# A change to a kernel

A Trainium2 kernel in raw Bass. Each change is traced through the code before it is run; then its result is given, and at the end why.

## The inputs

From the reference program:

~~~python
kernel_name = 'mk_prb_d1_jaxref_r8_a2012c'
_drawn_inputs = setup_inputs
def setup_inputs(seed: int=0):
    np.random.seed(seed)
    _w = jnp.asarray
    def _L0_attn_setup():
        import jax, jax.numpy as jnp
        import numpy as np
        NUM_HEADS = 16
        EPS = 1e-06
        def _phi(x):
            return jax.nn.elu(x) + 1.0
        key = jax.random.key(seed)
        ks = jax.random.split(key, 5)
        B, L, D = (4, 1024, 128)
        scale = 0.02
        return {'x': jax.random.normal(ks[0], (B, L, D), dtype=jnp.float32), 'Wq': jax.random.normal(ks[1], (D, D), dtype=jnp.float32) * scale, 'Wk': jax.random.normal(ks[2], (D, D), dtype=jnp.float32) * scale, 'Wv': jax.random.normal(ks[3], (D, D), dtype=jnp.float32) * scale, 'Wo': jax.random.normal(ks[4], (D, D), dtype=jnp.float32) * scale}
    _L0_attn_in = _L0_attn_setup()
    def _L0_ffn_setup():
        import jax, jax.numpy as jnp
        import numpy as np
        B, S, D, H, O, E, K = (4, 256, 128, 256, 128, 8, 2)
        key = jax.random.key(seed)
        ks = jax.random.split(key, 8)
        x = jax.random.normal(ks[0], (B, S, D), dtype=jnp.float32)
        gate_w = jax.random.uniform(ks[1], (E, D), dtype=jnp.float32, minval=-1, maxval=1) * np.sqrt(6.0 / D)
        gate_b = jnp.zeros((E,), dtype=jnp.float32)
        w1 = jax.random.uniform(ks[2], (E, D, H), dtype=jnp.float32, minval=-1, maxval=1) * np.sqrt(6.0 / D)
        b1 = jnp.zeros((E, H), dtype=jnp.float32)
        w2 = jax.random.uniform(ks[3], (E, H, O), dtype=jnp.float32, minval=-1, maxval=1) * np.sqrt(6.0 / H)
        b2 = jnp.zeros((E, O), dtype=jnp.float32)
        return {'x': x, 'gate_w': gate_w, 'gate_b': gate_b, 'w1': w1, 'b1': b1, 'w2': w2, 'b2': b2}
    _L0_ffn_in = _L0_ffn_setup()
    _d = {'L0_attn_x': _L0_attn_in['x'], 'L0_attn_Wq': _L0_attn_in['Wq'], 'L0_attn_Wk': _L0_attn_in['Wk'], 'L0_attn_Wv': _L0_attn_in['Wv'], 'L0_attn_Wo': _L0_attn_in['Wo'], 'L0_ffn_gate_w': _L0_ffn_in['gate_w'], 'L0_ffn_gate_b': _L0_ffn_in['gate_b'], 'L0_ffn_w1': _L0_ffn_in['w1'], 'L0_ffn_b1': _L0_ffn_in['b1'], 'L0_ffn_w2': _L0_ffn_in['w2'], 'L0_ffn_b2': _L0_ffn_in['b2']}
    _x0 = _d['L0_attn_x']
    _d['L0_attn_x'] = jax.random.normal(jax.random.fold_in(jax.random.key(seed), 1), (8, 256, 128), dtype=_x0.dtype)
    del _x0
    return _d
def setup_inputs(seed=0):
    import zlib
    import numpy as np
    out = dict(_drawn_inputs(seed))
    spreads = {'L0_ffn_gate_b': (0.0, 0.1), 'L0_ffn_b1': (0.0, 0.1), 'L0_ffn_b2': (0.0, 0.1)}
    factors = {'L0_attn_Wq': 8.0, 'L0_attn_Wk': 8.0, 'L0_attn_Wv': 8.0, 'L0_attn_Wo': 8.0}
    for name, (base, spread) in spreads.items():
        noise = np.random.default_rng([zlib.crc32(name.encode()), seed]).standard_normal(out[name].shape)
        drawn = base * np.exp(spread * noise) if base else spread * noise
        out[name] = jnp.asarray(drawn.astype(out[name].dtype))
    for name, factor in factors.items():
        out[name] = (out[name] * factor).astype(out[name].dtype)
    return out
~~~

## The kernel

This version passes the check below. Parts that the changes do not touch are left out, as marked.

~~~python
from contextlib import ExitStack
import numpy as np
import concourse.bass as bass
from concourse import mybir
F32 = mybir.dt.float32
BF16 = mybir.dt.bfloat16
U32 = mybir.dt.uint32
I32 = mybir.dt.int32
ALU = mybir.AluOpType
ACT = mybir.ActivationFunctionType
AX_X = mybir.AxisListType.X
P = 128
# ... lines 13 to 17 left out
PAIRS = [(1, 4), (1, 2), (2, 3), (0, 3), (0, 7), (0, 2), (0, 4), (3, 4), (4, 7), (2, 7), (2, 4), (4, 6), (5, 6), (2, 6),
         (0, 6), (6, 7), (3, 6), (1, 6), (1, 7), (1, 3), (0, 1), (1, 5), (2, 5), (3, 5), (3, 7), (5, 7), (0, 5), (4, 5)]
NP = len(PAIRS)
def visits_bound(tiles):
    meets = [[len({e for c in PAIRS[a:b + 1] for e in c}) for b in range(NP)] for a in range(NP)]
    best = [meets[0][b] for b in range(NP)]
    best = [max(meets[a][b] for a in range(b + 1)) for b in range(NP)]
    bounds = [max(best)]
    for _ in range(tiles - 1):
        best = [max(best[a] + meets[a][b] for a in range(b + 1)) for b in range(NP)]
        bounds.append(max(best))
# ... lines 29 to 35 stand in the diff
    visits = visits_bound(T)[-1]
    def every(v):
        return np.broadcast_to(np.asarray(v, dtype=np.float32), (D, len(v)))
    tokens = np.arange(T)
    parts = [
        (rows[:, None] < rows[None, :]).astype(np.float32),
        (head[:, None] == head[None, :]).astype(np.float32),
        (head[:, None] == np.arange(HEADS)[None, :]).astype(np.float32),
        every([pair_key(i, j) for i, j in PAIRS]),
        every(np.arange(E) + BIAS_OF_KEY),
        ((tokens // 2)[None, :] * (2 * P) + rows[:, None] * 2 + (tokens % 2)[None, :]).astype(np.float32),
        np.array([[float(e in c) for c in PAIRS] for e in expert_of], dtype=np.float32),
        (tile_of * P)[:, None].astype(np.float32),
# ... lines 49 to 62 stand in the diff
    T = B * S // P
    NBLK = T // 4
    BW = 4 * P
    R = S // P
    KV = 2 * D
    KVG = KV + E
# ... lines 69 to 76 stand in the diff
    NH, NHP, NYP, NW = 4, 3, 3, 6
    assert D == P and R == 2 and NBLK == 4 and E == 8 and NP == E * (E - 1) // 2
    assert sorted_dram.shape == (T * P, ROW)
    PARTS = [(0, 2), (2, 4), (4, 8), (8, 12), (12, 16)]
    NORM_DVE = [[0, 1], [], [], [], []]
    NORM_ACT = [[], [2, 3], [4, 5, 6], [8, 9], [12, 13]]
    NORM_POOL = [[], [], [7], [10, 11], [14, 15]]
    EARLY, LATE = slice(0, 8), slice(8, T)
# ... lines 85 to 90 stand in the diff
    sorted_view = sorted_dram.rearrange("(s p) c -> p s c", p=P)
    with ExitStack() as ctx:
        def sb(name, shape, dt=F32):
            return ctx.enter_context(nc.sbuf_tensor(name, shape, dt))
        def sem(name):
            return ctx.enter_context(nc.semaphore(name))
        x_tok = sb("x_tok", [P, T, D])
        xrow = sb("xrow", [P, T, ROW])
        xT = sb("xT", [P, T * P])
        ident_t = sb("ident", [P, P])
        cst = sb("cst", list(consts.shape))
# ... lines 102 to 111 stand in the diff
        before_bf = sb("before_bf", [P, P], BF16)
        eps = sb("eps", [P, 1])
        warm = sb("warm", [P, 2])
        stats = sb("stats", [P, T, 6])
# ... lines 116 to 123 left out
        vext = sb("vext", [P, T, NV])
        kv = sb("kv", [P, B, NV])
# ... lines 126 to 130 left out
        logits = sb("logits", [P, T, E])
# ... lines 132 to 135 left out
        of_pair = sb("of_pair", [P, T, NP], BF16)
        shifted = sb("shifted", [P, T, 8])
        expd = sb("expd", [P, T, 8])
        expsum = sb("expsum", [P, T])
        rexpsum = sb("rexpsum", [P, T])
        gate2 = sb("gate2", [P, T, TOP])
# ... lines 142 to 148 stand in the diff
        slot = sb("slot", [P, T], U32)
        ends_in = sb("ends_in", [P, NP])
        overlap = sb("overlap", [P, NP])
        meets = sb("meets", [P, NP])
# ... lines 153 to 165 stand in the diff
        expert_keys = cst[:, at[3]:at[4]]
        token_no = cst[:, at[4]:at[5]]
        in_pair = cst[:, at[5]:at[6]]
        tile_from = cst[:, at[6]:at[7]]
# ... lines 170 to 176 stand in the diff
        q_ps = [banks[:, i, :] for i in (2, 4, 2, 7)]
        vg_four = [banks[:, i:i + 2, 0:R * (D + E)].rearrange("p b (r n) -> p b r n", r=R) for i in (2, 6, 2, 6)]
# ... lines 179 to 188 stand in the diff
        xsT_ps = [banks[:, n % 2, :] for n in range(len(XGROUPS))]
        h_ps = [banks[:, 2 + i, 0:KC * P] for i in range(NHP)]
        y_ps = [banks[:, i, 0:D] for i in (6, 5, 7)]
        x_in = [sem(f"x_in{i}") for i in range(len(PARTS))]
# ... lines 193 to 199 stand in the diff
        w2_in = sem("w2_in")
        w1_in = [sem(f"w1_in{i}") for i in range(NW)]
        eps_set = sem("eps_set")
        ones_set = sem("ones_set")
        rows_set = sem("rows_set")
# ... lines 205 to 239 left out
        gated_done = sem("gated_done")
        row_done = sem("row_done")
        shift_dve_done = sem("shift_dve_done")
        exp_dve_done = sem("exp_dve_done")
# ... lines 244 to 252 stand in the diff
        table_done = sem("table_done")
        k_done = sem("k_done")
        kexp_done = sem("kexp_done")
        v_done = sem("v_done")
# ... lines 257 to 265 left out
        att_done = sem("att_done")
        attT_done = sem("attT_done")
        attT_copied = sem("attT_copied")
# ... lines 269 to 272 left out
        xs_in = [sem(f"xs_in{i}") for i in range(len(XGROUPS))]
        xsT_done = sem("xsT_done")
        xsT_act = sem("xsT_act")
        xsT_dve = sem("xsT_dve")
        token_done = sem("token_done")
        l1_done = sem("l1_done")
        h_done = sem("h_done")
        l2_done = sem("l2_done")
        acc_done = sem("acc_done")
# ... lines 282 to 285 left out
        def blk_tiles(k):
            return slice(4 * k, 4 * k + 4)
# ... lines 288 to 294 left out
            return sum(t >= a for a, _ in PAIR_GROUPS)
        def group_of_visit(i):
            return sum(min(i // 2, T - 1) >= a for a, _ in XGROUPS) - 1
        def offsets_of(engine, row, i, top):
# ... lines 299 to 305 stand in the diff
                a, b = PARTS[i]
                sp.dma_start(x_tok[:, a:b, :].rearrange("p (b r) d -> p b r d", r=R),
                             x_view[:, a // R:b // R]).then_inc(x_in[i], 16)
            for i in range(len(PARTS)):
                load_x(i)
            sp.dma_start(cst[:], consts).then_inc(consts_in, 16)
# ... lines 312 to 318 stand in the diff
                sp.dma_start(out_view[:, 2 * k:2 * k + 2],
                             res[:, blk_tiles(k), :].rearrange("p (b r) d -> p b r d", r=R)).then_inc(base_out, 16)
            def load_rows(n):
                a, b = XGROUPS[n]
                sp.dma_start(xs[:, a * ROW:b * ROW].rearrange("p (s c) -> p s c", c=ROW), sorted_view[:, a:b, :]
                             ).then_inc(xs_in[n], 16)
# ... lines 325 to 331 stand in the diff
                load_w1(i, woffs[i])
            sp.wait_ge(dispatched, 16 * T)
            for n in range(len(XGROUPS)):
                load_rows(n)
            for k in range(NBLK):
                store_base(k)
            for i in range(NW, NI):
                if i % LOADS == 0:
                    woffs = offsets_of(mybir.EngineType.SP, 0, i, W_TOP)
                load_w1(i, woffs[i % LOADS])
            sp.wait_ge(out_written, 16 * T)
        @block.gpsimd
        def _(pool):
# ... lines 345 to 348 left out
            def normalise(i):
# ... lines 350 to 353 left out
                nc.gpsimd.tensor_tensor(xrow[:, ts, 0:D], x_tok[:, ts, :], mean_var[:, ts, 0:1].to_broadcast(many),
                                        ALU.subtract).then_inc(centred, 1)
                pool.wait_ge(centred, i - 1)
                nc.gpsimd.tensor_tensor(xrow[:, ts, 0:D], xrow[:, ts, 0:D], rstd[:, ts].unsqueeze(2).to_broadcast(many),
                                        ALU.mult).then_inc(xn_pool_done, len(NORM_POOL[i]))
            def shift():
                pool.wait_ge(top_done, EARLY.stop)
                nc.gpsimd.tensor_tensor(shifted[:, EARLY, :], top8[:, EARLY, :],
                                        top8[:, EARLY, 0:1].to_broadcast([P, 8, 8]), ALU.subtract).then_inc(shift_done, 1)
            def gate_values():
                pool.wait_ge(rexpsum_done, 1)
                nc.gpsimd.tensor_tensor(gate2[:, EARLY, :], expd[:, EARLY, 0:TOP],
                                        rexpsum[:, EARLY].unsqueeze(2).to_broadcast([P, 8, TOP]), ALU.mult
                                        ).then_inc(gate2_done, 1)
                pool.wait_ge(gate2_done, 1)
                pool.wait_ge(chosen_done, 1)
                nc.gpsimd.tensor_tensor(gated[:, EARLY], chosen[:, EARLY],
                                        gate2[:, EARLY, :].unsqueeze(3).to_broadcast([P, 8, TOP, E]), ALU.mult
                                        ).then_inc(gated_done, 1)
# ... lines 373 to 385 stand in the diff
                by_dve, by_act, by_pool = normalised(parts_with(t) - 1)
                pool.wait_ge(slot_done, 1 if g == 0 else 2)
                if g < 2:
# ... lines 389 to 395 stand in the diff
                nc.gpsimd.indirect_dma_start(
                    out=sorted_dram, out_offset=bass.IndirectOffsetOnAxis(ap=slot[:, t:t + 1], axis=0),
                    in_=xrow[:, t, :], in_offset=None).then_inc(dispatched, 16)
            def token_numbers(n):
                a, b = XGROUPS[n]
# ... lines 401 to 406 stand in the diff
                    pool.wait_ge(base_out, 16 * NBLK)
                pool.wait_ge(acc_done, BOUND[s])
                nc.gpsimd.indirect_dma_start(
                    out=out_rows, out_offset=bass.IndirectOffsetOnAxis(ap=token[:, s:s + 1], axis=0),
                    in_=acc[:, s * D:(s + 1) * D], in_offset=None, compute_op=ALU.add).then_inc(out_written, 16)
            nc.gpsimd.memset(vext[:, :, D:NV], 1.0).then_inc(vext_set, 1)
# ... lines 413 to 416 left out
            shift()
            gate_values()
            for t in range(T):
                dispatch(t)
# ... lines 421 to 426 stand in the diff
        def _(act):
            nc.scalar.dma_start(ident_t[:], ident_in_dram).then_inc(ident_in, 16)
            nc.scalar.dma_start(wkvg_f[:], wkvg).then_inc(wkvg_in, 16)
            act.wait_ge(eps_set, 1)
# ... lines 431 to 437 left out
            def normalise(i):
                for t in NORM_ACT[i]:
                    act.wait_ge(offset_done, i)
                    nc.scalar.activation(xrow[:, t, 0:D], x_tok[:, t, :], ACT.Identity, bias=offset[:, t:t + 1],
                                         scale=rstd[:, t:t + 1]).then_inc(xn_act_done, 1)
            def copy_xT(i):
                act.wait_ge(xT_done, i + 1)
                cols = xT[:, part_cols(i)]
                nc.scalar.copy(cols, xT_ps[i][:, 0:cols.shape[1]]).then_inc(xT_copied, 1)
            def exp_gates(half):
                if half == 0:
                    act.wait_ge(shift_done, 1)
                    nc.scalar.activation(expd[:, EARLY, :], shifted[:, EARLY, :], ACT.Exp).then_inc(exp_done, 1)
                else:
                    act.wait_ge(shift_dve_done, 1)
                    nc.scalar.activation(expd[:, LATE, :], shifted[:, LATE, :], ACT.Exp).then_inc(exp_dve_done, 1)
            def copy_v(b):
                act.wait_ge(logits_done, b // 2 + 1)
                nc.scalar.copy(vext[:, R * b:R * b + R, 0:D], vg_four[b // 2][:, b % 2, :, 0:D]).then_inc(v_done, 1)
            def exp_k(k):
                act.wait_ge(k_done, k + 1)
                nc.scalar.activation(kf[:, blk_tiles(k), :], k_ps[k], ACT.Exp).then_inc(kexp_done, 1)
                nc.scalar.activation(k_relu[:, blk_tiles(k), :], k_ps[k], ACT.Relu).then_inc(kexp_done, 1)
            def exp_q(k):
                act.wait_ge(q_done, k + 1)
                nc.scalar.activation(qf[:, blk_cols(k)], q_ps[k], ACT.Exp).then_inc(qexp_done, 1)
                nc.scalar.activation(q_relu[:, blk_cols(k)], q_ps[k], ACT.Relu).then_inc(qexp_done, 1)
# ... lines 465 to 473 stand in the diff
                nc.scalar.copy(xsT[:, a * P:b * P], xsT_ps[n][:, 0:(b - a) * P]).then_inc(xsT_act, 1)
            def relu(i):
                act.wait_ge(l1_done, i + 1)
                if i >= NH:
                    act.wait_ge(l2_done, i - NH + 1)
                for c in range(KC):
                    nc.scalar.activation(h[:, i % NH, c, :], h_ps[i % NHP][:, c * P:(c + 1) * P], ACT.Relu,
                                         bias=w1_now[:, i % NW, H + c:H + c + 1]).then_inc(h_done, 1)
# ... lines 482 to 506 left out
            exp_gates(1)
            exp_k(2)
            exp_q(1)
            exp_k(3)
# ... lines 511 to 517 stand in the diff
            for i in range(NI):
                relu(i)
                if i == 2:
                    copy_xsT(2)
                if i == 14:
                    copy_xsT(4)
        @block.vector
        def _(dve):
            def statistics(i, half=None):
                a, b = PARTS[i]
                if half is not None:
                    a, b = a + 2 * half, a + 2 * half + 2
# ... lines 530 to 544 left out
            def normalise(i):
                dve.wait_ge(rstd_done, i + 1)
                for t in NORM_DVE[i]:
                    nc.vector.tensor_scalar(xrow[:, t, 0:D], x_tok[:, t, :], mean_var[:, t, 0:1], rstd[:, t:t + 1],
                                            ALU.subtract, ALU.mult).then_inc(xn_done, 1)
            def take_logits(q):
# ... lines 551 to 553 left out
                nc.vector.tensor_tensor(logits[:, blk_tiles(q), :].rearrange("p (b r) e -> p b r e", r=R),
                                        vg_four[q][:, :, :, D:D + E],
                                        gate_bias[:].unsqueeze(1).unsqueeze(1).to_broadcast([P, 2, R, E]), ALU.add
# ... lines 557 to 564 left out
            def find_pair(g):
                ts = slice(*PAIR_GROUPS[g])
                many = [P, ts.stop - ts.start, NP]
# ... lines 568 to 570 left out
                nc.vector.tensor_scalar(idxk[:, ts, :], idx8[:, ts, 0:TOP], float(BIAS_OF_KEY), None, ALU.add
# ... lines 572 to 578 left out
            def choose(half):
                ts = LATE if half else EARLY
                dve.wait_ge(idxk_done, pairs_known(ts.stop - 1))
                nc.vector.tensor_tensor(chosen[:, ts], expert_keys.unsqueeze(1).unsqueeze(1).to_broadcast([P, 8, TOP, E]),
                                        idxk[:, ts, :].unsqueeze(3).to_broadcast([P, 8, TOP, E]), ALU.is_equal
                                        ).then_inc(chosen_done, 1)
            def pair_starts():
# ... lines 586 to 588 left out
                nc.vector.tensor_tensor_scan(start_of[:, 1:NP + 1], ones[:, 0:NP], rank_ps[:, T, :], 0.0,
                                             ALU.mult, ALU.add).then_inc(start_done, 1)
            def places(n, ts):
                many = [P, ts.stop - ts.start, NP]
                dve.wait_ge(start_done, 1)
                nc.vector.tensor_tensor(placed[:, ts, :], rank_ps[:, ts, :],
                                        start_of[:, 0:NP].unsqueeze(1).to_broadcast(many), ALU.add
# ... lines 596 to 601 left out
                with nc.allow_low_precision(reason="a row's number"):
                    nc.vector.reduce_sum(slot[:, ts], picked[:, ts, :], AX_X).then_inc(slot_done, 1)
            def visits():
                dve.wait_ge(start_done, 1)
                nc.vector.tensor_scalar(ends_in[:], start_of[:, 1:NP + 1], tile_to, None, ALU.min
                                        ).then_inc(table_step, 1)
                dve.wait_ge(table_step, 1)
                nc.vector.scalar_tensor_tensor(out=overlap[:], in0=start_of[:, 0:NP], scalar=tile_from, in1=ends_in[:],
# ... lines 610 to 615 left out
            def order_visits():
# ... lines 617 to 619 left out
                nc.vector.tensor_scalar(is_visit[:], visit_no, order[:], visited[:], ALU.is_equal, ALU.mult
                                        ).then_inc(table_step, 1)
            def keep_table():
                dve.wait_ge(table_made, 1)
                nc.vector.tensor_scalar(table[:], table_ps, nowhere, None, ALU.add).then_inc(table_done, 1)
            def late_shift():
                dve.wait_ge(top_done, T)
                nc.vector.tensor_tensor(shifted[:, LATE, :], top8[:, LATE, :], top8[:, LATE, 0:1].to_broadcast([P, 8, 8]),
                                        ALU.subtract).then_inc(shift_dve_done, 1)
            def shares():
                dve.wait_ge(exp_done, 1)
                nc.vector.reduce_sum(expsum[:, EARLY], expd[:, EARLY, :], AX_X).then_inc(expsum_done, 1)
                dve.wait_ge(expsum_done, 1)
                nc.vector.reciprocal(rexpsum[:, EARLY], expsum[:, EARLY]).then_inc(rexpsum_done, 1)
            def late_gates():
                dve.wait_ge(exp_dve_done, 1)
                nc.vector.reduce_sum(expsum[:, LATE], expd[:, LATE, :], AX_X).then_inc(gate_step, 1)
                dve.wait_ge(gate_step, 1)
                nc.vector.reciprocal(rexpsum[:, LATE], expsum[:, LATE]).then_inc(gate_step, 1)
                dve.wait_ge(gate_step, 2)
                nc.vector.tensor_tensor(gate2[:, LATE, :], expd[:, LATE, 0:TOP],
                                        rexpsum[:, LATE].unsqueeze(2).to_broadcast([P, 8, TOP]), ALU.mult
                                        ).then_inc(gate_step, 1)
                dve.wait_ge(gate_step, 3)
                dve.wait_ge(chosen_done, 2)
                nc.vector.tensor_tensor(gated[:, LATE], chosen[:, LATE],
                                        gate2[:, LATE, :].unsqueeze(3).to_broadcast([P, 8, TOP, E]), ALU.mult
                                        ).then_inc(gate_step, 1)
# ... lines 648 to 655 stand in the diff
                nc.vector.scalar_tensor_tensor(out=kf[:, ts, :], in0=kf[:, ts, :], scalar=1.0, in1=k_relu[:, ts, :],
                                               op0=ALU.min, op1=ALU.add).then_inc(kf_done, 1)
            def finish_q(k):
                dve.wait_ge(qexp_done, 2 * k + 2)
                nc.vector.scalar_tensor_tensor(out=qf[:, blk_cols(k)], in0=qf[:, blk_cols(k)], scalar=1.0,
                                               in1=q_relu[:, blk_cols(k)], op0=ALU.min, op1=ALU.add).then_inc(qf_done, 1)
            def mask_kv(k):
                dve.wait_ge(kv_done, k + 1)
                nc.vector.tensor_tensor(kv[:, 2 * k:2 * k + 2, :],
                                        kv_ps[k].rearrange("p (b n) -> p b n", b=2)[:, :, 0:NV],
                                        kv_mask.unsqueeze(1).to_broadcast([P, 2, NV]), ALU.mult
                                        ).then_inc(kvmask_done, 1)
            def divide(k):
                ts = blk_tiles(k)
                four = num_ps[k][:, :, 0:2 * NV].rearrange("p b (r n) -> p b r n", r=2)
                dve.wait_ge(num_done, k + 1)
                nc.vector.tensor_scalar(den[:, ts, :].rearrange("p (b r) h -> p b r h", r=2), four[:, :, :, D:NV],
                                        DEN_EPS, None, ALU.add).then_inc(den_done, 1)
# ... lines 674 to 676 left out
                for b in range(2):
                    tb = slice(4 * k + 2 * b, 4 * k + 2 * b + 2)
                    nc.vector.tensor_tensor(
# ... lines 680 to 682 left out
                        ).then_inc(att_done, 1)
            def residual(k):
                dve.wait_ge(wo_done, k + 1)
                nc.vector.tensor_tensor(res[:, blk_tiles(k), :], wo_ps[k].rearrange("p (t d) -> p t d", t=4),
                                        x_tok[:, blk_tiles(k), :], ALU.add).then_inc(res_done, 1)
            def copy_xsT(n):
# ... lines 689 to 700 stand in the diff
            inverse_deviation(0)
            normalise(0)
            inverse_deviation(1)
            statistics(2)
# ... lines 705 to 750 left out
            order_visits()
            divide(3)
            keep_table()
            residual(0)
# ... lines 755 to 774 stand in the diff
                pe.wait_ge(ones_set, 1)
                for _ in range(times):
                    last = nc.tensor.matmul(where, ones[:], ones[:], start=True, stop=True)
                last.then_inc(pe_warm, 1)
            def transpose_x(i):
# ... lines 780 to 789 left out
                first, end = PARTS[i]
                for t in range(first, end):
                    last = nc.tensor.transpose(xT_ps[i][:, (t - first) * P:(t - first + 1) * P], xrow[:, t, 0:D],
                                               ident_t[:])
                last.then_inc(xT_done, 1)
            def project_vg(b):
# ... lines 796 to 800 left out
                for r in range(R):
                    last = nc.tensor.matmul(vg_four[b // 2][:, b % 2, r, :], xT[:, (R * b + r) * P:(R * b + r + 1) * P],
                                            wkvg_f[:, D:KVG], start=True, stop=True)
                last.then_inc(vg_done, 1)
            def project_k(k):
# ... lines 806 to 809 left out
                for j in range(4):
                    t = 4 * k + j
                    last = nc.tensor.matmul(k_ps[k][:, j, :], xT[:, t * P:(t + 1) * P], wkvg_f[:, 0:D],
                                            start=True, stop=True)
                last.then_inc(k_done, 1)
            def rank_rows(g):
                if g == 0:
                    pe.wait_ge(ones_set, 3)
                    pe.wait_ge(before_set, 1)
                    nc.tensor.matmul(rank_ps, ones_bf[:, 0:P],
                                     zero_bf[:, 0:(T + 1) * NP].rearrange("p (t c) -> p t c", c=NP),
# ... lines 821 to 824 left out
                for t in range(a, b):
                    last = nc.tensor.matmul(rank_ps[:, t + 1:T + 1, :], ones_bf[:, 0:P],
                                            of_pair[:, t:t + 1, :].to_broadcast([P, T - t, NP]),
                                            start=False, stop=(t == T - 1))
                if b == T:
                    last.then_inc(rank_done, 1)
            def project_q(k):
# ... lines 832 to 834 left out
                elif k == 1:
                    pe.wait_ge(kexp_done, 2)
                elif k == 2:
                    pe.wait_ge(att_done, 2)
# ... lines 839 to 841 left out
            def order_visits():
                pe.wait_ge(table_step, 4)
                pe.wait_ge(kvmask_done, NBLK)
                nc.tensor.matmul(order_ps, before, visited[:], start=True, stop=True).then_inc(order_done, 1)
            def make_table():
                pe.wait_ge(table_step, 6)
                nc.tensor.matmul(table_ps, table_cols, is_visit[:], start=True, stop=True).then_inc(table_made, 1)
            def keys_values(k):
# ... lines 850 to 854 left out
                    pe.wait_ge(kvmask_done, 1 if k == 2 else 3)
                for b in range(2):
                    for r in range(2):
                        t = 4 * k + 2 * b + r
# ... lines 859 to 872 stand in the diff
                if k == 1:
                    pe.wait_ge(kexp_done, 6)
                elif k >= 2:
                    pe.wait_ge(att_done, 2 * (k - 1))
                for j in range(4):
                    t = 4 * k + j
                    last = nc.tensor.matmul(num_ps[k][:, j // 2, (j % 2) * NV:(j % 2 + 1) * NV],
                                            qf[:, t * P:(t + 1) * P], kv[:, t // 2, :], start=True, stop=True)
                last.then_inc(num_done, 1)
            def transpose_att(k):
                pe.wait_ge(att_done, 2 * k + 2)
                if k:
                    pe.wait_ge(attT_copied, k)
                else:
                    pe.wait_ge(qexp_done, 4)
                for j in range(4):
                    last = nc.tensor.transpose(attT_ps[:, j * P:(j + 1) * P], att[:, 4 * k + j, :], ident_t[:])
                last.then_inc(attT_done, 1)
# ... lines 891 to 910 stand in the diff
                if n < 2:
                    pe.wait_ge(att_done, 2 * NBLK)
                elif n % 2 == 0:
                    pe.wait_ge(xsT_act, n // 2)
                else:
                    pe.wait_ge(xsT_dve, n // 2)
                a, b = XGROUPS[n]
                for s in range(a, b):
                    last = nc.tensor.transpose(xsT_ps[n][:, (s - a) * P:(s - a + 1) * P], xs[:, s * ROW:s * ROW + D],
                                               ident_t[:])
                last.then_inc(xsT_done, 1)
            def first_product(i, toff):
                n = group_of_visit(i)
                pe.wait_ge(w1_in[i % NW], 16 * (i // NW + 1))
                pe.wait_ge(xsT_act, n // 2 + 1)
                if n:
                    pe.wait_ge(xsT_dve, (n + 1) // 2)
                if i < 2:
                    pe.wait_ge(att_done, 2 * NBLK)
                elif i == 2:
                    pe.wait_ge(attT_copied, NBLK)
                else:
                    pe.wait_ge(h_done, KC * (i - NHP + 1))
                for c in range(KC):
                    last = nc.tensor.matmul(h_ps[i % NHP][:, c * P:(c + 1) * P], w1_now[:, i % NW, c * P:(c + 1) * P],
                                            xsT[:, bass.ds(toff, P)], start=True, stop=True)
                last.then_inc(l1_done, 1)
            def second_product(i, woff):
                pe.wait_ge(h_done, KC * (i + 1))
                if i == 0:
                    pe.wait_ge(table_done, 1)
# ... lines 942 to 948 stand in the diff
                                            start=(c == 0), stop=(c == KC - 1))
                last.then_inc(l2_done, 1)
            warm_up(WARM_UPS)
# ... lines 952 to 977 left out
            project_k(3)
            numerator(1)
            transpose_att(0)
# ... lines 981 to 987 stand in the diff
            order_visits()
            project_out(0)
            make_table()
# ... lines 991 to 995 left out
            toffs = offsets_of(mybir.EngineType.PE, 1, 0, T_TOP)
            woffs = offsets_of(mybir.EngineType.PE, 0, 0, W_TOP)
            project_out(3)
            pe.wait_ge(w2_in, 16)
            transpose_rows(0)
            transpose_rows(1)
            for i in range(NI + 2):
                if i < NI:
# ... lines 1004 to 1011 stand in the diff
                    transpose_rows(4)
                if i >= 2:
                    if i > 2 and (i - 2) % LOADS == 0:
                        woffs = offsets_of(mybir.EngineType.PE, 0, i - 2, W_TOP)
                    second_product(i - 2, woffs[(i - 2) % LOADS])
def kernel(L0_attn_x, L0_attn_Wq, L0_attn_Wk, L0_attn_Wv, L0_attn_Wo, L0_ffn_gate_w, L0_ffn_gate_b,
           L0_ffn_w1, L0_ffn_b1, L0_ffn_w2, L0_ffn_b2):
    import concourse.bacc as bacc
    from concourse.bass_utils import run_bass_kernel_spmd
# ... lines 1021 to 1038 stand in the diff
        "wkvg": np.ascontiguousarray(np.concatenate(
            [np.asarray(L0_attn_Wk), np.asarray(L0_attn_Wv), np.asarray(L0_ffn_gate_w).T], axis=1)),
        "wq": np.ascontiguousarray(L0_attn_Wq),
        "wo": np.ascontiguousarray(L0_attn_Wo),
# ... lines 1043 to 1050 stand in the diff
            for n, a in arrays.items()]
    sorted_dram = nc.dram_tensor("sorted_dram", (T * P, row), F32, kind="Internal").ap()
    out = nc.dram_tensor("out", x.shape, F32, kind="ExternalOutput").ap()
    linear_attention_with_pair_sorted_experts(nc, *args, sorted_dram, out)
    r = run_bass_kernel_spmd(nc, [{f"in_{n}": a for n, a in arrays.items()}], core_ids=[0])
    return np.asarray(r.results[0]["out"])
~~~

## The check

Each version is built for the chip and then run in the instruction-level simulator with its race detector on. The run must end, and the outputs must be finite and agree with the reference within bounds. A version can fail by a data race, a semaphore race, a deadlock, NaN or inf, wrong values, a read of memory that it has not written, or a refusal by the build. The simulator fills memory that was never written with NaN and refuses most reads of bytes that still belong to an earlier tile.

## Change 1, to the kernel above

~~~diff
--- before.py
+++ after.py
@@ -29,7 +29,7 @@
     return bounds
 def pair_key(i, j):
     return (i + BIAS_OF_KEY) * (j + BIAS_OF_KEY)
-def shape_constants(D, E, T, row, wrow):
+def shape_constants(D, E, T, wrow):
     rows = np.arange(D)
     head = rows // (D // HEADS)
     tile_of, expert_of = rows // E, rows % E
@@ -49,14 +49,14 @@
         ((tile_of + 1) * P)[:, None].astype(np.float32),
         every(np.arange(visits)),
     ]
-    nowhere = [0, (T - 1) * P, (T - 1) * row + D + 1 + E]
-    table = np.stack([expert_of * wrow, tile_of * P, tile_of * row + D + 1 + expert_of], axis=1) - np.array(nowhere)
+    nowhere = [0, (T - 1) * P]
+    table = np.stack([expert_of * wrow, tile_of * P], axis=1) - np.array(nowhere)
     parts.append(table.astype(np.float32))
     last = np.zeros((D, 1), dtype=np.float32)
-    last[0:3, 0] = nowhere
+    last[0:2, 0] = nowhere
     parts.append(last)
     return np.ascontiguousarray(np.concatenate(parts, axis=1))
-def linear_attention_with_pair_sorted_experts(nc, x, ident_in_dram, wkvg, wq, wo, gate_b, w1b, w2, b2_blocks, consts,
+def linear_attention_with_pair_sorted_experts(nc, x, ident_in_dram, wkvg, wq, wo, gate_b, w1b, w2, consts,
                                               sorted_dram, out):
     B, S, D = x.shape
     E = gate_b.shape[0]
@@ -69,8 +69,9 @@
     NV = D + HEADS
     H = 2 * D
     KC = H // P
-    WROW = H + KC
-    ROW = D + 1 + E + 1
+    WROW = H + D
+    W1ROW = H + KC
+    ROW = D + 1 + E
     LOADS, AHEAD = 8, 3
     BOUND = visits_bound(T)
     NI = BOUND[-1]
@@ -85,6 +86,7 @@
     PAIR_GROUPS = [(0, 8), (8, 12), (12, 16)]
     XGROUPS = [(0, 2), (2, 4), (4, 8), (8, 12), (12, 16)]
     WARM_UPS = 11
+    GATE_TILES, GATE_VISITS, GATE_GROUPS = [4, T], [(0, 8), (8, NI)], [2, len(XGROUPS)]
     x_view = x.rearrange("b (p r) d -> p b r d", r=R)
     out_view = out.rearrange("b (p r) d -> p b r d", r=R)
     out_rows = out.rearrange("b s d -> (b s) d")
@@ -102,10 +104,9 @@
         wkvg_f = sb("wkvg_f", [P, KVG])
         wq_f = sb("wq_f", [P, D])
         wo_f = sb("wo_f", [P, D])
-        b2_f = sb("b2_f", list(b2_blocks.shape))
         gate_bias = sb("gate_bias", [P, E])
         w2_all = sb("w2_all", [P, E * WROW])
-        w1_now = sb("w1_now", [P, NW, WROW])
+        w1_now = sb("w1_now", [P, NW, W1ROW])
         ones = sb("ones", [P, P])
         ones_bf = sb("ones_bf", [P, BW], BF16)
         zero_bf = sb("zero_bf", [P, BW], BF16)
@@ -142,7 +143,9 @@
         chosen = sb("chosen", [P, T, TOP, E])
         gated = sb("gated", [P, T, TOP, E])
         gates = sb("gates", [P, T, E])
-        gatesT = sb("gatesT", [4 * E, NBLK * P])
+        gatesT = sb("gatesT", [P, 2, P])
+        gate_of = sb("gate_of", [P, NI])
+        y = sb("y", [P, 2, D])
         start_of = sb("start_of", [P, NP + 1])
         placed = sb("placed", [P, T, NP])
         picked = sb("picked", [P, T, NP])
@@ -153,13 +156,13 @@
         visited = sb("visited", [P, 1])
         order = sb("order", [P, 1])
         is_visit = sb("is_visit", [P, NI])
-        table = sb("table", [3, NI], I32)
+        table = sb("table", [2, NI], I32)
         xs = sb("xs", [P, T * ROW])
         xsT = sb("xsT", [P, T * P])
         token = sb("token", [P, T], U32)
         h = sb("h", [P, NH, KC, P])
         acc = sb("acc", [P, T * D])
-        at = np.cumsum([0, P, NV, NP, E, T, NP, 1, 1, NI, 3, 1]).tolist()
+        at = np.cumsum([0, P, NV, NP, E, T, NP, 1, 1, NI, 2, 1]).tolist()
         before = cst[:, at[0]:at[1]]
         kv_mask = cst[:, at[1]:at[2]]
         pair_keys = cst[:, at[2]:at[3]]
@@ -170,7 +173,7 @@
         tile_to = cst[:, at[7]:at[8]]
         visit_no = cst[:, at[8]:at[9]]
         table_cols = cst[:, at[9]:at[10]]
-        nowhere = cst[0:3, at[10]:at[11]]
+        nowhere = cst[0:2, at[10]:at[11]]
         assert at[11] == consts.shape[1]
         banks = ctx.enter_context(nc.psum_tensor("banks", [P, 8, 512], F32))
         xT_ps = [banks[:, i % 2, :] for i in range(len(PARTS))]
@@ -179,10 +182,11 @@
         k_ps = [banks[:, i, :].rearrange("p (t d) -> p t d", t=4) for i in (4, 1, 0, 5)]
         rank_ps = banks[:, 5, 0:(T + 1) * NP].rearrange("p (t c) -> p t c", c=NP)
         order_ps = banks[:, 6, 0:1]
-        table_ps = banks[0:3, 6, P:P + NI]
+        table_ps = banks[0:2, 6, P:P + NI]
         kv_ps = [banks[:, i, :] for i in (6, 7, 6, 6)]
         num_ps = [banks[:, 2:4, :] if k % 2 == 0 else banks[:, 0:2, :] for k in range(NBLK)]
-        gatesT_ps = banks[0:4 * E, 5, :]
+        gatesT_ps = [banks[:, 2, KC * P:KC * P + P], banks[:, 3, KC * P:KC * P + P]]
+        gate_of_ps = [banks[:, 4, KC * P:KC * P + NI], banks[:, 2, KC * P:KC * P + NI]]
         attT_ps = banks[:, 4, :]
         wo_ps = [banks[:, 5 if k % 2 == 0 else 7, :] for k in range(NBLK)]
         warm_ps = banks[:, 5, 0:P]
@@ -193,7 +197,6 @@
         ident_in = sem("ident_in")
         consts_in = sem("consts_in")
         gate_b_in = sem("gate_b_in")
-        b2_in = sem("b2_in")
         wkvg_in = sem("wkvg_in")
         wq_in = sem("wq_in")
         wo_in = sem("wo_in")
@@ -244,9 +247,11 @@
         gate_step = sem("gate_step")
         row_dve_done = sem("row_dve_done")
         gates_done = sem("gates_done")
-        gates_dve_done = sem("gates_dve_done")
         gatesT_done = sem("gatesT_done")
         gatesT_copied = sem("gatesT_copied")
+        gate_of_done = sem("gate_of_done")
+        gate_of_copied = sem("gate_of_copied")
+        y_done = sem("y_done")
         table_step = sem("table_step")
         order_done = sem("order_done")
         table_made = sem("table_made")
@@ -299,7 +304,7 @@
             return nc.values_load_multi_w_load_instructions(
                 table[row:row + 1, i:min(i + LOADS, NI)], engines=[engine], min_val=0, max_val=top,
                 skip_runtime_bounds_check_because="sums of one-hot picks from a table of offsets")[1]
-        W_TOP, T_TOP, G_TOP = (E - 1) * WROW, (T - 1) * P, (T - 1) * ROW + D + 1 + E
+        W_TOP, T_TOP = (E - 1) * WROW, (T - 1) * P
         @block.sync
         def _(sp):
             def load_x(i):
@@ -312,7 +317,6 @@
             sp.dma_start(gate_bias[:], gate_b.partition_broadcast(P)).then_inc(gate_b_in, 16)
             sp.dma_start(wq_f[:], wq).then_inc(wq_in, 16)
             sp.dma_start(wo_f[:], wo).then_inc(wo_in, 16)
-            sp.dma_start(b2_f[:], b2_blocks).then_inc(b2_in, 16)
             sp.dma_start(w2_all[:], w2).then_inc(w2_in, 16)
             def store_base(k):
                 sp.wait_ge(res_done, k + 1)
@@ -325,7 +329,7 @@
             def load_w1(i, woff):
                 if i >= NW:
                     sp.wait_ge(h_done, KC * (i - NW + 1))
-                sp.dma_start(w1_now[:, i % NW, :], w1b[:, bass.ds(woff, WROW)]).then_inc(w1_in[i % NW], 16)
+                sp.dma_start(w1_now[:, i % NW, :], w1b[:, bass.ds(woff, W1ROW)]).then_inc(w1_in[i % NW], 16)
             sp.wait_ge(table_done, 1)
             woffs = offsets_of(mybir.EngineType.SP, 0, 0, W_TOP)
             for i in range(NW):
@@ -373,13 +377,10 @@
                 pool.wait_ge(gated_done, 1)
                 nc.gpsimd.tensor_tensor(xrow[:, EARLY, D + 1:D + 1 + E], gated[:, EARLY, 0, :], gated[:, EARLY, 1, :],
                                         ALU.add).then_inc(row_done, 1)
-                nc.gpsimd.tensor_tensor(gates[:, EARLY, :], gated[:, EARLY, 0, :], gated[:, EARLY, 1, :],
-                                        ALU.add).then_inc(gates_done, 1)
             def fill_rows():
                 pool.wait_ge(consts_in, 16)
                 nc.gpsimd.tensor_copy(before_bf[:], before).then_inc(before_set, 1)
                 nc.gpsimd.tensor_copy(xrow[:, :, D:D + 1], token_no.unsqueeze(2)).then_inc(rows_set, 1)
-                nc.gpsimd.memset(xrow[:, :, ROW - 1:ROW], 0.0).then_inc(rows_set, 1)
                 nc.gpsimd.memset(start_of[:, 0:1], 0.0).then_inc(start_set, 1)
             def dispatch(t):
                 g = t // 4
@@ -389,7 +390,7 @@
                     pool.wait_ge(row_done, 1)
                 else:
                     pool.wait_ge(row_dve_done, 1)
-                pool.wait_ge(rows_set, 2)
+                pool.wait_ge(rows_set, 1)
                 pool.wait_ge(xn_done, by_dve)
                 pool.wait_ge(xn_act_done, by_act)
                 pool.wait_ge(xn_pool_done, by_pool)
@@ -401,6 +402,13 @@
                 pool.wait_ge(xs_in[n], 16)
                 nc.gpsimd.tensor_copy(token[:, a:b], xs[:].rearrange("p (s c) -> p s c", c=ROW)[:, a:b, D]
                                       ).then_inc(token_done, 1)
+            def take_gates(half):
+                first, end = (0, GATE_TILES[0]) if half == 0 else GATE_TILES
+                if half:
+                    pool.wait_ge(gatesT_done, 1)
+                nc.gpsimd.tensor_copy(gates[:, first:end, :],
+                                      xs[:].rearrange("p (s c) -> p s c", c=ROW)[:, first:end, D + 1:D + 1 + E]
+                                      ).then_inc(gates_done, 1)
             def give_back(s):
                 if s == 0:
                     pool.wait_ge(token_done, len(XGROUPS))
@@ -421,6 +429,8 @@
             nc.gpsimd.memset(acc[:], 0.0).then_inc(acc_set, 1)
             for n in range(len(XGROUPS)):
                 token_numbers(n)
+                if n + 1 in GATE_GROUPS:
+                    take_gates(GATE_GROUPS.index(n + 1))
             for s in range(T):
                 give_back(s)
         @block.scalar
@@ -465,9 +475,6 @@
             def copy_attT(k):
                 act.wait_ge(attT_done, k + 1)
                 nc.scalar.copy(attT[:, blk_cols(k)], attT_ps).then_inc(attT_copied, 1)
-            def copy_gatesT():
-                act.wait_ge(gatesT_done, 1)
-                nc.scalar.copy(gatesT[:], gatesT_ps).then_inc(gatesT_copied, 1)
             def copy_xsT(n):
                 a, b = XGROUPS[n]
                 act.wait_ge(xsT_done, n + 1)
@@ -511,7 +518,6 @@
             copy_attT(0)
             exp_q(2)
             exp_q(3)
-            copy_gatesT()
             for k in range(1, NBLK):
                 copy_attT(k)
             copy_xsT(0)
@@ -648,8 +654,6 @@
                 dve.wait_ge(gate_step, 4)
                 nc.vector.tensor_tensor(xrow[:, LATE, D + 1:D + 1 + E], gated[:, LATE, 0, :], gated[:, LATE, 1, :], ALU.add
                                         ).then_inc(row_dve_done, 1)
-                nc.vector.tensor_tensor(gates[:, LATE, :], gated[:, LATE, 0, :], gated[:, LATE, 1, :], ALU.add
-                                        ).then_inc(gates_dve_done, 1)
             def finish_k(k):
                 ts = blk_tiles(k)
                 dve.wait_ge(kexp_done, 2 * k + 2)
@@ -689,12 +693,27 @@
                 a, b = XGROUPS[n]
                 dve.wait_ge(xsT_done, n + 1)
                 nc.vector.tensor_copy(xsT[:, a * P:b * P], xsT_ps[n][:, 0:(b - a) * P]).then_inc(xsT_dve, 1)
-            def accumulate(i, toff, goff):
+            def keep_gates(half):
+                rows = GATE_TILES[half] * E
+                dve.wait_ge(gatesT_done, half + 1)
+                nc.vector.tensor_copy(gatesT[0:rows, half, :], gatesT_ps[half][0:rows, :]).then_inc(gatesT_copied, 1)
+            def keep_picked_gates(half):
+                a, b = GATE_VISITS[half]
+                dve.wait_ge(gate_of_done, half + 1)
+                nc.vector.tensor_copy(gate_of[:, a:b], gate_of_ps[half][:, a:b]).then_inc(gate_of_copied, 1)
+            def take_y(i, woff):
                 dve.wait_ge(l2_done, i + 1)
+                if i >= 2:
+                    dve.wait_ge(acc_done, i - 1)
+                nc.vector.tensor_tensor(y[:, i % 2, :], y_ps[i % NYP], w2_all[:, bass.ds(woff + KC * D, D)], ALU.add
+                                        ).then_inc(y_done, 1)
+            def accumulate(i, toff):
+                dve.wait_ge(y_done, i + 1)
+                dve.wait_ge(gate_of_copied, 1 if i < GATE_VISITS[0][1] else 2)
                 mine = acc[:, bass.ds(toff, D)]
                 if i:
                     dve.wait_ge(acc_done, i)
-                nc.vector.scalar_tensor_tensor(out=mine, in0=y_ps[i % NYP], scalar=xs[:, bass.ds(goff, 1)], in1=mine,
+                nc.vector.scalar_tensor_tensor(out=mine, in0=y[:, i % 2, :], scalar=gate_of[:, i:i + 1], in1=mine,
                                                op0=ALU.mult, op1=ALU.add).then_inc(acc_done, 1)
             statistics(0)
             statistics(1)
@@ -755,20 +774,29 @@
             residual(1)
             residual(2)
             toffs = {0: offsets_of(mybir.EngineType.DVE, 1, 0, T_TOP)}
-            goffs = {0: offsets_of(mybir.EngineType.DVE, 2, 0, G_TOP)}
+            woffs = {0: offsets_of(mybir.EngineType.DVE, 0, 0, W_TOP)}
             residual(3)
             dve.wait_ge(acc_set, 1)
+            dve.wait_ge(w2_in, 16)
+            copy_xsT(1)
+            keep_gates(0)
+            keep_picked_gates(0)
+            take_y(0, woffs[0][0])
             for i in range(NI):
-                if i == 0:
-                    copy_xsT(1)
-                if i == 4:
+                if i == 3:
                     copy_xsT(3)
-                accumulate(i, toffs[i // LOADS][i % LOADS], goffs[i // LOADS][i % LOADS])
+                if i == 5:
+                    keep_gates(1)
+                if i == 6:
+                    keep_picked_gates(1)
+                if i + 1 < NI:
+                    take_y(i + 1, woffs[(i + 1) // LOADS][(i + 1) % LOADS])
+                accumulate(i, toffs[i // LOADS][i % LOADS])
                 j = i + AHEAD
                 if j % LOADS == 0 and j < NI:
                     toffs[j // LOADS] = offsets_of(mybir.EngineType.DVE, 1, j, T_TOP)
-                if j % LOADS == 1 and j < NI:
-                    goffs[j // LOADS] = offsets_of(mybir.EngineType.DVE, 2, j - 1, G_TOP)
+                if j % LOADS == 1 and j - 1 < NI:
+                    woffs[(j - 1) // LOADS] = offsets_of(mybir.EngineType.DVE, 0, j - 1, W_TOP)
         @block.tensor
         def _(pe):
             def warm_up(times, where=warm_ps):
@@ -859,14 +887,22 @@
                         last = nc.tensor.matmul(kv_ps[k][:, 256 * b:256 * b + NV], kf[:, t, :], vext[:, t, :],
                                                 start=(r == 0), stop=(r == 1))
                 last.then_inc(kv_done, 1)
-            def transpose_gates():
-                pe.wait_ge(kexp_done, 2 * NBLK)
-                pe.wait_ge(gates_done, 1)
-                pe.wait_ge(gates_dve_done, 1)
-                for k in range(NBLK):
-                    last = nc.tensor.transpose(gatesT_ps[:, k * P:(k + 1) * P],
-                                               gates[:, blk_tiles(k), :].rearrange("p t e -> p (t e)"), ident_t[:])
-                last.then_inc(gatesT_done, 1)
+            def transpose_gates(half):
+                pe.wait_ge(gates_done, half + 1)
+                tiles = GATE_TILES[half]
+                if half:
+                    pe.wait_ge(h_done, KC * 5)
+                else:
+                    pe.wait_ge(att_done, 2 * NBLK)
+                nc.tensor.transpose(gatesT_ps[half][0:tiles * E, :], gates[:, 0:tiles, :].rearrange("p t e -> p (t e)"),
+                                    ident_t[:]).then_inc(gatesT_done, 1)
+            def pick_gates(half):
+                pe.wait_ge(gatesT_copied, half + 1)
+                pe.wait_ge(attT_copied, NBLK)
+                a, b = GATE_VISITS[half]
+                rows = GATE_TILES[half] * E
+                nc.tensor.matmul(gate_of_ps[half][:, a:b], gatesT[0:rows, half, :], is_visit[0:rows, a:b],
+                                 start=True, stop=True).then_inc(gate_of_done, 1)
             def numerator(k):
                 pe.wait_ge(kvmask_done, k + 1)
                 pe.wait_ge(qf_done, k + 1)
@@ -891,20 +927,16 @@
             def project_out(k):
                 if k == 0:
                     pe.wait_ge(wo_in, 16)
-                    pe.wait_ge(b2_in, 16)
-                    pe.wait_ge(gatesT_copied, 1)
+                    pe.wait_ge(kexp_done, 2 * NBLK)
                 elif k == 1:
                     pe.wait_ge(qexp_done, 2 * NBLK)
                 elif k >= 2:
                     pe.wait_ge(res_done, k - 1)
-                for j in range(4):
-                    nc.tensor.matmul(wo_ps[k][:, j * P:(j + 1) * P], gatesT[:, k * P:(k + 1) * P],
-                                     b2_f[:, j * P:(j + 1) * P], start=(j == 0), stop=False)
                 pe.wait_ge(attT_copied, k + 1)
                 for j in range(4):
                     t = 4 * k + j
                     last = nc.tensor.matmul(wo_ps[k][:, j * P:(j + 1) * P], attT[:, t * P:(t + 1) * P], wo_f[:],
-                                            start=False, stop=(j == 3))
+                                            start=True, stop=True)
                 last.then_inc(wo_done, 1)
             def transpose_rows(n):
                 pe.wait_ge(xs_in[n], 16)
@@ -942,7 +974,7 @@
                 elif i < NYP:
                     pe.wait_ge(res_done, NBLK - NYP + 1 + i)
                 else:
-                    pe.wait_ge(acc_done, i - NYP + 1)
+                    pe.wait_ge(y_done, i - NYP + 1)
                 for c in range(KC):
                     last = nc.tensor.matmul(y_ps[i % NYP], h[:, i % NH, c, :],
                                             w2_all[:, bass.ds(woff + c * D, D)],
@@ -981,7 +1013,6 @@
             project_q(2)
             keys_values(3)
             project_q(3)
-            transpose_gates()
             numerator(2)
             numerator(3)
             transpose_att(1)
@@ -1004,8 +1035,15 @@
                     if i and i % LOADS == 0:
                         toffs = offsets_of(mybir.EngineType.PE, 1, i, T_TOP)
                     first_product(i, toffs[i % LOADS])
+                if i == 0:
+                    transpose_gates(0)
                 if i == 1:
+                    pick_gates(0)
                     transpose_rows(2)
+                if i == 6:
+                    transpose_gates(1)
+                if i == 7:
+                    pick_gates(1)
                 if i == 4:
                     transpose_rows(3)
                 if i == 12:
@@ -1021,18 +1059,15 @@
     x = np.ascontiguousarray(L0_attn_x)
     E, D, H = L0_ffn_w1.shape
     T = x.shape[0] * x.shape[1] // P
-    row = D + 1 + E + 1
+    row = D + 1 + E
     w1 = np.asarray(L0_ffn_w1).transpose(1, 0, 2)
     b1 = np.asarray(L0_ffn_b1).reshape(E, H // P, P).transpose(2, 0, 1)
     w2 = np.asarray(L0_ffn_w2).reshape(E, H // P, P, D).transpose(2, 0, 1, 3).reshape(P, E, (H // P) * D)
-    row_w = H + H // P
-    w2 = np.concatenate([w2, np.zeros((P, E, H // P), dtype=np.float32)], axis=2)
+    row_w = H + D
+    w2 = np.concatenate([w2, np.broadcast_to(np.asarray(L0_ffn_b2)[None], (P, E, D))], axis=2)
     w1b = np.zeros((P, E, row_w), dtype=np.float32)
     w1b[:, :, 0:H] = w1
     w1b[:, :, H:H + H // P] = b1
-    b2_blocks = np.zeros((4, E, 4, D), dtype=np.float32)
-    for t in range(4):
-        b2_blocks[t, :, t] = np.asarray(L0_ffn_b2)
     arrays = {
         "x": x,
         "ident": np.eye(D, dtype=np.float32),
@@ -1043,8 +1078,7 @@
         "gate_b": np.ascontiguousarray(L0_ffn_gate_b),
         "w1b": np.ascontiguousarray(w1b.reshape(P, -1)),
         "w2": np.ascontiguousarray(w2.reshape(P, -1)),
-        "b2_blocks": b2_blocks.reshape(4 * E, 4 * D),
-        "consts": shape_constants(D, E, T, row, row_w),
+        "consts": shape_constants(D, E, T, row_w),
     }
     nc = bacc.Bacc("TRN2", target_bir_lowering=False, num_devices=1)
     args = [nc.dram_tensor(f"in_{n}", a.shape, mybir.dt.from_np(a.dtype), kind="ExternalInput").ap()
~~~

### Trace

1. The diff in order.
   - Constants: the table loses its third row (`nowhere` and `table` now have 2), and the b2 blocks go.
   - Shapes: `WROW` = 256+128 = 384, `W1ROW` = 258, `ROW` = 137; the zero column of `xrow` goes.
   - SBUF: `b2_f` goes, `w2_all` becomes [128, 3072], `gatesT` [128, 2, 128], and `gate_of` and `y` are new.
   - PSUM: `gatesT_ps` moves to banks 2 and 3, columns 256:384. `gate_of_ps` is new in banks 4 and 2 from column 256.
   - Semaphores: `b2_in` and `gates_dve_done` go; `gate_of_done`, `gate_of_copied` and `y_done` are new.
   - SP: no b2 load, and `load_w1` reads 258 columns.
   - Pool: `gates` comes from `xs` in `take_gates`, and `rows_set` is awaited at 1.
   - ACT: `copy_gatesT` goes.
   - DVE: `keep_gates`, `keep_picked_gates` and `take_y` are new, and the loop is reordered.
   - PE: `transpose_gates(half)` and `pick_gates(half)` are new, `project_out` loses the b2 matmuls, and `second_product` waits on `y_done`.
   - Host: b2 is placed behind w2.

2. Do host layouts match the offsets? `w2` is [128, 8, 256] joined to b2 broadcast to [128, 8, 128], so 384 per expert. `take_y` reads `woff + KC * D`, which is 256, for 128 columns: exactly b2. The top offset is 7·384 = 2688, and 2688+384 = 3072, the tensor's end. `w1b` also has 384 per expert, and `load_w1` takes W1, b1 within 258. These agree.

3. SBUF growth: `w2_all` gains 4032 bytes a partition and `y` 1024. `b2_f` returns 2048 and `gatesT` 1024. Growth is near 2 KiB plus `gate_of`; a total cannot be formed from the printed lines.

4. Is the gate algebra right? `gates[p, s, e]` is `xs` at column D+1+e, and its transpose has row s·8+e. `is_visit` rows are tile·8+expert, so `gatesT.T @ is_visit` gives `gate_of[p, visit]`. Half 0 uses rows 0..31 (tiles 0..3) for visits 0..7. Every full tile holds at least one pair, hence at least two visits, so the first eight visits lie in tiles 0..3. A visit that does not exist has a zero column and a gate of 0.

5. Are the new reads preceded by writes? `take_gates(0)` follows `token_numbers(1)`, so `xs_in[0]` and `xs_in[1]` have reached 16 and tiles 0..3 are present. `take_gates(1)` follows group 4, so tiles 4..15 are present. `take_y` reads `w2_all` behind `dve.wait_ge(w2_in, 16)`. `y` slot reuse is covered by `acc_done, i - 1`.

6. Removed waits: `project_out(0)` formerly gained `kexp_done` through the gate transpose. It now has `pe.wait_ge(kexp_done, 2 * NBLK)` itself, which frees bank 5 from `k_ps[3]`. Each wo matmul is a one-instruction group in its own 128 columns, so `start=True` on all four loses nothing.

7. Do the new PSUM pieces collide with h? `h_ps` is banks 2, 3, 4, columns 0:256, so no bytes overlap, yet banks are shared. At i=0 PE issues `first_product(0)` into bank 2, then `transpose_gates(0)` writes bank 2, partitions 0..31. Its waits are `gates_done` 1 and `att_done` 8; neither covers `relu(0)`, in which ACT reads bank 2. The Trainium skill's PSUM page says that two engines in one bank and quadrant at once raise a collision, even at disjoint columns. Likewise `first_product(2)` writes bank 4 while DVE may be in `keep_picked_gates(0)`, with no wait on `gate_of_copied`. These overlaps are possible and depend on timing.

8. Half 0 progress. DVE does `copy_xsT(1)`, `keep_gates(0)`, `keep_picked_gates(0)`, `take_y(0)`. PE does `transpose_rows(1)`, `first_product(0)`, `transpose_gates(0)`, then at i=1 `first_product(1)` and `pick_gates(0)`. The pick needs `gatesT_copied` 1, which DVE gives before any `take_y`. It goes through.

9. `copy_xsT(3)` now stands at DVE i=3. Before it DVE has done `take_y(3)` (in trip 2), which needs `l2_done` 4, from `second_product(3)` at PE i=5. PE issues `transpose_rows(3)` at i=4, so `xsT_done` 4 arrives. It goes through.

10. Half 1 on PE. At i=6: `first_product(6)`, then `transpose_gates(1)` with `gates_done` 2 and `h_done` 10, i.e. `relu(4)`. `relu(4)` needs `l2_done` 1, long given. `gates_done` 2 needs `gatesT_done` 1 and `xs_in[4]`, both reachable. Then `second_product(4)`, bringing `l2_done` to 5; its wait is `y_done` 2. At i=7: `first_product(7)` (`h_done` 10), then `pick_gates(1)`, which waits `gatesT_copied` 2. Only after that comes `second_product(5)`.

11. Who gives `gatesT_copied` 2? `keep_gates(1)`, at DVE `if i == 5`. The trips before it are: i=0 `take_y(1)`, `accumulate(0)`; i=1 `take_y(2)`; i=2 `take_y(3)`; i=3 `take_y(4)`; i=4 `take_y(5)`, `accumulate(4)`. `take_y(5)` begins with `dve.wait_ge(l2_done, i + 1)`, that is 6.

12. `l2_done` rises once per `second_product`, so 6 comes from `second_product(5)`. That one is called with i-2 = 5 at PE i=7, below `if i == 7: pick_gates(1)` in the same trip. So DVE in `take_y(5)` waits for PE to leave `pick_gates(1)`, and PE there waits for DVE to pass `take_y(5)` and run `keep_gates(1)`. `l2_done` stays at 5 and `gatesT_copied` at 1.

13. Can another line break the ring? `gatesT_copied` is incremented only in `keep_gates`, now that `copy_gatesT` is gone, and `l2_done` is shown incremented only at the end of `second_product`. Both queues issue in program order, and a semaphore wait holds its queue. No data value changes the trip numbers. The ring closes on every schedule.

14. Weighing: the gate algebra, layouts and SBUF lifetimes hold. The bank sharing of step 7 is a possible collision that could be reported earlier in time, but it depends on overlap. The ring between `pick_gates(1)` and `take_y(5)` is certain. The forecast is that the kernel does not finish: PE stops at trip 7 and DVE at trip 4.

Verdict before the run: it deadlocks (chance of passing: 3 in 100).

### Result

The version failed with a data race.

~~~text
PsumBankConflict: PSUM bank conflict (core 0): Activation READ(banks) and the earlier PE WRITE(banks) both use PSUM bank 2, partitions 0-31, and nothing orders them: the earlier instruction is PE instruction #158 and engine Activation is only synchronized with PE instructions through #157.
Prior Instruction I-2858 :  PE Matmult wait:S[att_done]>=8 out=[dt.float32@banks_set+1280:[[4096, 32], [1, 128]]] in=[dt.float32@ident_set:[[128, 128], [1, 128]], dt.float32@gates_set:[[128, 128], [1, 32]]] start_tensor_calc=True stop_tensor_calc=True is_transpose=True tile_size=(128, 32) tile_position=(0, 0)  update:S[gatesT_done]++1
Current Instruction I-790 : ACT Activation wait:S[l1_done]>=1 out=[dt.float32@h_set:[[1024, 128], [1, 128]]] in=[dt.float32@banks_set+1024:[[4096, 128], [1, 128]], dt.float32@w1_now_set+256:[[1548, 128], [1, 1]], 1, 0] func=ActivationFunctionType.Relu  update:S[h_done]++1
~~~

## Trying a fix

Step 7 found this: PE #158 is `transpose_gates(0)` at +1280 (bank 2, column 256), behind only `att_done` 8; Activation's `relu(0)` reads +1024. Each bank handover to or from `gatesT_ps` and `gate_of_ps` needs a wait; step 12's ring is mended too.

~~~diff
--- before.py
+++ after.py
@@ -786,5 +786,5 @@
                 if i == 3:
                     copy_xsT(3)
-                if i == 5:
+                if i == 4:
                     keep_gates(1)
                 if i == 6:
@@ -894,10 +894,13 @@
                     pe.wait_ge(h_done, KC * 5)
                 else:
-                    pe.wait_ge(att_done, 2 * NBLK)
+                    pe.wait_ge(h_done, KC)
                 nc.tensor.transpose(gatesT_ps[half][0:tiles * E, :], gates[:, 0:tiles, :].rearrange("p t e -> p (t e)"),
                                     ident_t[:]).then_inc(gatesT_done, 1)
             def pick_gates(half):
                 pe.wait_ge(gatesT_copied, half + 1)
-                pe.wait_ge(attT_copied, NBLK)
+                if half:
+                    pe.wait_ge(h_done, KC * 7)
+                else:
+                    pe.wait_ge(attT_copied, NBLK)
                 a, b = GATE_VISITS[half]
                 rows = GATE_TILES[half] * E
@@ -962,6 +965,11 @@
                 elif i == 2:
                     pe.wait_ge(attT_copied, NBLK)
+                    pe.wait_ge(gate_of_copied, 1)
                 else:
                     pe.wait_ge(h_done, KC * (i - NHP + 1))
+                    if i == 7:
+                        pe.wait_ge(gatesT_copied, 2)
+                    if i == 9:
+                        pe.wait_ge(gate_of_copied, 2)
                 for c in range(KC):
                     last = nc.tensor.matmul(h_ps[i % NHP][:, c * P:(c + 1) * P], w1_now[:, i % NW, c * P:(c + 1) * P],
~~~

Banks 2, 4, 3 and 2 now pass from reader to writer behind `h_done`, `gatesT_copied` or `gate_of_copied`. `keep_gates(1)` needs `gatesT_done` 2 and `take_y(4)`, which `transpose_gates(1)` and `second_product(4)` feed in PE trip 6, so `first_product(7)` proceeds. `keep_picked_gates(1)` needs `l2_done` 7 from trip 8, before the wait in `first_product(9)`. New rings are the main risk; none appears in this count. SBUF size and left-out lines remain smaller risks. Chance of passing: 84 in 100.

The patched version passed the check.

The run confirms the missing order in bank 2; no run tested the other waits or the move to `if i == 4` alone, and the patched version was not run on a chip. "behind only `att_done` 8" is false: `transpose_gates(0)` also waits for `gates_done` 1. The patch cures the fault. It gives up overlap: PE waits for `relu(0)`, `relu(6)` and DVE's copies at visits 2, 7 and 9.

## Why change 1 failed

The deciding rule, that different engines sharing a bank and 32-partition quadrant conflict even at disjoint columns, stands on the Trainium skill's PSUM page. Before the change `gatesT_ps` lay in bank 5, away from every `h_ps`: `kexp_done` freed that bank from `k_ps[3]`, and `gatesT_copied` held `project_out(0)`.

A chip would be exposed too: by that page an overlap of a TensorE write and a ScalarE read raises `PSUM_COLLISION` and mostly returns wrong data (not run).

The trace in hindsight. Step 7 found the reported pair, but called the overlap dependent on timing, and step 14 ranked it below the ring as merely possible. That assumed that the check needs an actual overlap. The message reports the conflict because "nothing orders them", so a missing order is enough, and this pair sits at visit 0, before PE's trip 7.

The ring of steps 11 to 13 recounts correctly, but it was not reached in the failing run. The patched version lacks it, because `keep_gates(1)` now runs at `if i == 4`, ahead of `take_y(5)`.

Step 7's second pair, `first_product(2)` against `keep_picked_gates(0)`, is likewise unordered in the failing version. The step left out others, among them `keep_gates(0)` against `relu(0)` (two reads), and `pick_gates(1)` against `relu(6)` and `first_product(9)` against `keep_picked_gates(1)` in bank 2. The patched version orders all the pairs named here; none of them was reported by a run.

To carry over. When PSUM pieces are packed into a bank that another engine reads or writes, look for a wait ordering each new access against that engine by bank and quadrant, whatever the columns. Under a checker of missing order, rank an unordered pair by where it first occurs and not by how likely the overlap is.
